# A change to a kernel

A Trainium2 kernel in raw Bass. Each change is traced through the code before it is run; then its result is given, and at the end why.

## The inputs

The reference program's inputs, by name, type and shape:

~~~text
x: float32 [12500, 128]
src: int32 [412500]
dst: int32 [412500]
edge_attr_64: float32 [412500, 64]
L0_gnn_W_in: float32 [128, 128]
L0_gnn_b_in: float32 [128]
L0_gnn_W_out: float32 [128, 128]
L0_gnn_b_out: float32 [128]
L0_gnn_w_ih: float32 [384, 256]
L0_gnn_w_hh: float32 [384, 128]
L0_gnn_b_ih: float32 [384]
L0_gnn_b_hh: float32 [384]
L1_gnn_W1: float32 [320, 128]
L1_gnn_b1: float32 [128]
L1_gnn_W2: float32 [128, 128]
L1_gnn_b2: float32 [128]
L1_gnn_Wa: float32 [64, 1]
L1_gnn_ba: float32 [1]
~~~

## The kernel

This version passes the check below. Parts that the changes do not touch are left out, as marked.

~~~python
import concourse.bass as bass
from concourse import mybir
import numpy as np
F32 = mybir.dt.float32
I32 = mybir.dt.int32
BF16 = mybir.dt.bfloat16
ALU = mybir.AluOpType
ACT = mybir.ActivationFunctionType
AXX = mybir.AxisListType.X
P = 128
N, D, E, BOND = 12500, 128, 412500, 64
NB = -(-N // P)
# ... lines 13 to 16 left out
TP = 125
# ... lines 18 to 20 left out
HALF = RING // 2
# ... lines 22 to 52 left out
PT = 10
# ... lines 54 to 80 left out
        self.engine, self.sem, self.base, self.turn, self.per, self.n = engine, sem, 0, 0, 0, 0
# ... lines 82 to 95 left out
    def wait(self, mark=None):
# ... lines 97 to 104 left out
class Core:
    def __init__(self, nc, ins, out):
# ... lines 107 to 110 left out
        self.iota = self.consts[:, 0:P]
# ... lines 112 to 116 left out
        self.before = sb("before", [P, P], BF16)
        self.after = sb("after", [P, P], BF16)
# ... lines 119 to 138 left out
        self.ba = sb("ba", [P, 1])
        self.sum_out = self.p3_flat[:, 0:(NB + 1) * (D + 1)].rearrange("p (b d) -> p b d", d=D + 1)
        self.spare = self.p3_flat[:, (NB + 1) * (D + 1):(NB + 1) * XW]
        self.bank = [nc.alloc_psum_tensor(f"bank{n}", [P, 512], F32) for n in range(8)]
        self.iota_p = self.bank[7][:, 0:P]
# ... lines 144 to 162 left out
        self.s_w = nc.alloc_semaphore("weights_in")
# ... lines 164 to 166 left out
    def sem(self, name):
        self.stage_sems.append(self.nc.alloc_semaphore(name))
        return self.stage_sems[-1]
# ... lines 170 to 177 left out
def load_constants_and_count(c):
# ... lines 179 to 188 left out
    after = scratch[:, 7000:7000 + TT // 2].bitcast(BF16)
# ... lines 190 to 197 left out
    cross, counts = c.bank[0][0:CG * HU, 0:CG * HV], c.bank[1][0:HU, 0:HV]
# ... lines 199 to 203 left out
    with nc.Block() as block:
# ... lines 205 to 223 left out
        def _(act):
            act.dma_start(c.consts[:, :], ins["consts"]).then_inc(s_const, 16)
            for n, name, width, part in ((W_IN, "W_in", D, P), (W_OUT, "W_out", D, P), (W_IH1, "w_ih1", 3 * D, P),
                                         (W_IH2, "w_ih2", 3 * D, P), (W_HH, "w_hh", 3 * D, P), (W_1A, "W1a", D, P),
                                         (W_1B, "W1b", D, P), (W_2, "W2", D, P), (W_1C, "W1c", D, BOND)):
                act.dma_start(c.weight(n, width, part), ins[name]).then_inc(c.s_w, 16)
            act.dma_start(c.w[0:BOND, W_A * D:W_A * D + 1], ins["Wa"]).then_inc(c.s_w, 16)
            for n, name, width in ((B_IH, "b_ih", 3 * D), (B_HH, "b_hh", 3 * D), (B_1, "b1", D)):
                act.dma_start(c.rows[0:1, n * D:n * D + width], ins[name]).then_inc(c.s_w, 16)
            act.dma_start(c.b2[:, :], ins["b2"].to_broadcast([P, D])).then_inc(c.s_w, 16)
            act.dma_start(c.ba[:, :], ins["ba"].to_broadcast([P, 1])).then_inc(c.s_w, 16)
            act.wait_ge(s_pads, 1)
            for edges in c.edges:
                act.dma_start(edges[SIDE:SIDE + QUADROWS, :].rearrange("(p k) r -> p k r", k=QW),
                             blank.unsqueeze(1).to_broadcast([P, QW, REC])).then_inc(s_out, 16)
# ... lines 239 to 254 left out
        def _(dve):
# ... lines 256 to 265 left out
            nc.vector.tensor_copy(c.iota_b[:, :], c.iota).then_inc(s_z, 1)
            dve.wait_ge(s_ids[1], 32)
            with dve.Fori(0, HSTEPS // 2) as i:
                step.loop(i, 4)
                for n in range(2):
# ... lines 271 to 274 left out
                    for dig, hot, width in ((digits[0], us[n], HU), (digits[1], vs[n], HV)):
                        nc.vector.tensor_tensor(
                            hot, dig.unsqueeze(2).to_broadcast([TP, HC, width]),
                            c.iota[0:TP, 0:width].unsqueeze(1).to_broadcast([TP, HC, width]),
                            ALU.is_equal).then_inc(s_dig, 1)
# ... lines 280 to 289 left out
            nc.vector.tensor_copy(c.flag[:, 0:1], c.bank[2][0:1, 0:1]).then_inc(s_cs, 1)
            nc.vector.tensor_scalar(c.flag[:, 1:2], c.bank[2][0:1, 0:1], 1.0, float(E + P), ALU.min, ALU.mult).then_inc(s_cs, 1)
            dve.wait_ge(s_cs, 3)
        @block.tensor
        def _(pe):
            pe.sem_inc(s_cnt, 1)
            pe.wait_ge(s_z, 8)
            nc.tensor.matmul(cross, zero16[:, 0:1].to_broadcast([TP, CG * HU]),
                             zero16[:, 0:1].to_broadcast([TP, CG * HV]), start=True, stop=False)
# ... lines 299 to 306 left out
            nc.tensor.matmul(cross, zero16[:, 0:1].to_broadcast([TP, CG * HU]),
                             zero16[:, 0:1].to_broadcast([TP, CG * HV]), start=False, stop=True).then_inc(s_cntd, 1)
# ... lines 309 to 314 left out
            nc.tensor.matmul(c.bank[2][0:1, 0:1], viol, c.ones_f[0:TP, 0:1], start=True, stop=True).then_inc(s_flag, 1)
def make_slot_tables(c, jobs, label, scratch):
# ... lines 317 to 325 left out
    with nc.Block() as block:
        @block.sync
        def _(sp):
            for k, (row, slotno, tables, col, limit, shift_by) in enumerate(jobs):
# ... lines 330 to 332 left out
                sp.dma_start(cnt, c.cnt_dram[row:row + 1, :].to_broadcast([P, BK])).then_inc(s_in, 16)
# ... lines 334 to 341 left out
        def _(dve):
            step = Chain(dve, s_step)
            step.link(nc.vector.memset(zero, 0.0))
            for k, (row, slotno, tables, col, limit, shift_by) in enumerate(jobs):
# ... lines 346 to 358 left out
                step.link(nc.vector.tensor_tensor(grid, upto.unsqueeze(1).to_broadcast([P, sg, BK]),
                                                  slotno.unsqueeze(2).to_broadcast([P, sg, BK]), ALU.is_le))
                step.link(nc.vector.reduce_sum(past, grid, AXX))
                step.link(nc.vector.tensor_tensor(grid, grid, tmp.unsqueeze(1).to_broadcast([P, sg, BK]), ALU.mult))
# ... lines 363 to 377 left out
def sort_by_dst(c):
    nc = c.nc
    s_step, s_h, s_rank, s_pos = c.sem("sort_steps"), c.sem("sort_hot"), c.sem("sort_ranks"), c.sem("sort_positions")
    s_run, s_go, s_bond = c.sem("sort_run_in"), c.sem("sort_go"), c.sem("sort_bonds_in")
    s_sc, s_bsc = c.sems("sort_scattered", PT), c.sems("sort_bonds_scattered", PT)
    pairs = c.pairs()
    pair = c.small[0:TP, 0:2 * PT].bitcast(I32).rearrange("p (k b) -> p k b", k=PT)
# ... lines 385 to 389 left out
    ranks, totals = c.bank[0][0:TP, 0:NB], c.bank[1][0:TP, 0:NB]
# ... lines 391 to 395 left out
    with nc.Block() as block:
        @block.sync
        def _(sp):
            sp.dma_start(run, c.run_dram[0:1, 0:NB].to_broadcast([TP, NB])).then_inc(s_run, 16)
            sp.wait_ge(s_run, 16)
        @block.vector
        def _(dve):
            unsorted = nc.vector.value_load(c.flag[0:1, 0:1], min_val=0, max_val=E)
            with dve.If(unsorted > 0):
                step = Chain(dve, s_step)
                dve.wait_ge(s_run, 16)
                with dve.Fori(0, TU) as i:
# ... lines 408 to 411 left out
                    step.link(nc.vector.tensor_copy(pair, pairs[:, bass.ds(i * PT, PT), :]))
                    for k in range(PT):
                        step.link(nc.vector.tensor_scalar(hi_i, pair[:, k, 1:2], 7, None, ALU.logical_shift_right))
                        step.link(nc.vector.tensor_copy(hi, hi_i))
                        nc.vector.tensor_scalar(hot, c.iota_b[0:TP, 0:NB], hi, None, ALU.is_equal).then_inc(s_h, 1)
# ... lines 417 to 434 left out
        def _(pool):
            unsorted = nc.gpsimd.value_load(c.flag[0:1, 0:1], min_val=0, max_val=E)
            with pool.If(unsorted > 0):
                with pool.Fori(0, TU) as i:
                    for k in range(PT):
                        pool.wait_ge(s_bsc[k], 16 * i)
                    pool.sem_inc(s_go, 1)
                    pool.dma_start(bond, bonds[:, bass.ds(i * (PT * BOND), PT * BOND)]).then_inc(s_bond, 16)
                    pool.wait_ge(s_bond, 16 * i + 16)
                    for k in range(PT):
                        pool.wait_ge(s_pos, i * PT + k + 1)
                        pool.sem_inc(s_go, 1)
                        pool.indirect_dma_start(
                            out=c.ids_d, out_offset=bass.IndirectOffsetOnAxis(ap=pos[:, k:k + 1], axis=0),
                            in_=pair[:, k, :], in_offset=None).then_inc(s_sc[k], 16)
# ... lines 450 to 460 left out
def list_ids_by_slot(c):
# ... lines 462 to 472 left out
    turned = [[c.bank[2 * k + n][:, 0:W] for n in range(2)] for k in range(2)]
    runs = c.ids_d
    grouped = lambda ap: ap.rearrange("p (g k) -> p g k", k=HALF)
    with nc.Block() as block:
        @block.sync
        def _(sp):
            with nc.allow_non_contiguous_dma(reason="one start per partition"):
                sp.dma_start(starts, c.d_tables[0].rearrange("o (s p) -> p (o s)", p=P)).then_inc(s_tab, 16)
            sp.dma_start(blocks, c.d_tables[2].to_broadcast([P, SCOLS])).then_inc(s_tab, 16)
# ... lines 482 to 544 left out
def sum_in_first(c):
    nc = c.nc
    s_tab, s_ready, s_zero, s_go = c.sem("p_tables"), c.sem("p_iota"), c.sem("p_zeroed"), c.sem("p_go")
    s_ids, s_g = c.sems("p_ids_in", LOOK), c.sems("p_gathered", DEEP)
    s_hot, s_digits, s_agg, s_acc = c.sem("p_hot"), c.sem("p_digit_hot"), c.sem("p_summed"), c.sem("p_added")
    s_digits_read, s_counted, s_cross = c.sem("p_digits_read"), c.sem("p_counted"), c.sem("p_cross_copied")
    s_cnt, s_out = c.sem("p_counts"), c.sem("p_counts_out")
    s_x = c.sem("p_x_in")
# ... lines 553 to 568 left out
    cross = [c.bank[4 + s][0:HALF * HU, 0:HALF * HV] for s in range(2)]
    counts = c.bank[6][0:HU, 0:2 * HV]
    with nc.Block() as block:
# ... lines 572 to 595 left out
        def _(dve):
            nc.vector.tensor_copy(c.iota_p, c.iota).then_inc(s_ready, 1)
            nc.vector.memset(gath[:, :, D:W], 1.0).then_inc(s_zero, 1)
            nc.vector.memset(c.p3_x[:, NB - 1:NB + 1, :], 0.0).then_inc(s_zero, 1)
            dve.wait_ge(s_zero, 2)
            dve.wait_ge(s_ready, 1)
            def mark(i, g, ahead=0):
# ... lines 603 to 605 left out
                nc.vector.tensor_tensor(hot[g % 2], local.unsqueeze(2).to_broadcast([P, HALF, P]),
                                        c.iota_p.unsqueeze(1).to_broadcast([P, HALF, P]), ALU.is_equal).then_inc(s_hot, 1)
                dve.wait_ge(s_digits_read, u + 1)
                for hot_d, plane, width in ((his[g % 2], SRC_HI, HU), (los[g % 2], SRC_LO, HV)):
                    for s in range(2):
                        digit = ids[g][:, plane + 4 * s, :].bitcast(I32)
                        nc.vector.tensor_tensor(hot_d[:, s, :, :], digit.unsqueeze(2).to_broadcast([P, HALF, width]),
                                                c.iota_p[:, 0:width].unsqueeze(1).to_broadcast([P, HALF, width]),
                                                ALU.is_equal).then_inc(s_digits, 1)
            def turn(i):
                for g in range(LOOK):
# ... lines 617 to 619 left out
                    for k in range(HALF):
                        r, cols = k // 2, slice(k % 2 * W, (k % 2 + 1) * W)
                        if k % 2 == 0:
                            dve.wait_ge(s_agg, u * PAIRS + (GRPS * PAIRS + r + 1))
                        to = c.acc[:, bass.ds(blocks[k], 1), :].rearrange("p o d -> p (o d)")
                        dve.wait_ge(s_acc, u * HALF + (k + 2 * BANKS))
                        nc.vector.tensor_tensor(to, c.bank[r % BANKS][:, cols], to, ALU.add).then_inc(s_acc, 1)
# ... lines 627 to 638 left out
        def _(act):
            act.wait_ge(s_zero, 2)
            act.dma_start(c.p3_x[:, 0:NB - 1, :], c.ins["x"][0:(NB - 1) * P, :].rearrange("(b p) d -> p b d", p=P)).then_inc(s_x, 16)
            act.dma_start(c.p3_x[0:LAST, NB - 1, :], c.ins["x"][(NB - 1) * P:N, :]).then_inc(s_x, 16)
# ... lines 643 to 650 left out
            act.wait_ge(s_x, 32)
            act.wait_ge(c.s_xpad, 16)
        @block.gpsimd
        def _(pool):
            pool.wait_ge(s_zero, 2)
            with pool.Fori(0, TURNS_P) as i:
                for g in range(LOOK):
                    u = i * LOOK + g
                    pool.wait_ge(s_ids[g], 32 * i + 32)
                    pool.wait_ge(s_agg, u * PAIRS + PAIRS)
                    pool.sem_inc(s_go, 1)
# ... lines 662 to 668 left out
        def _(pe):
            pe.sem_inc(s_digits_read, 2)
            pe.sem_inc(s_agg, GRPS * PAIRS)
            pe.sem_inc(s_acc, 2 * BANKS)
            pe.wait_ge(s_zero, 2)
            def count(u, g):
                pe.wait_ge(s_digits, u * 4 + 4)
                for s in range(2):
                    last = nc.tensor.matmul(cross[s], his[g % 2][:, s, :, :].rearrange("p k d -> p (k d)"),
                                            los[g % 2][:, s, :, :].rearrange("p k d -> p (k d)"),
                                            start=False, stop=False, skip_group_check=True)
                last.then_inc(s_digits_read, 1)
            def blank(start):
                for s in range(2):
                    last = nc.tensor.matmul(cross[s], c.zeros_b[:, 0:1].to_broadcast([P, HALF * HU]),
                                            c.zeros_b[:, 0:1].to_broadcast([P, HALF * HV]),
                                            start=start, stop=not start, skip_group_check=True)
                return last
            blank(True)
            with pe.Fori(0, TURNS_P) as i:
                for g in range(LOOK):
                    u = i * LOOK + g
                    count(u, g)
                    pe.wait_ge(s_hot, u + 1)
                    for r in range(PAIRS):
                        pe.wait_ge(s_acc, u * HALF + (2 * r + 2))
                        for k in range(2 * r, 2 * r + 2):
                            at = g % GRPS * HALF + k
                            pe.wait_ge(s_g[at], 32 * i + 16 * (g // GRPS + 1))
                            last = nc.tensor.matmul(c.bank[r % BANKS][:, k % 2 * W:(k % 2 + 1) * W], hot[g % 2][:, k, :],
                                                    gath[:, at, :], start=True, stop=True)
                        last.then_inc(s_agg, 1)
            blank(False).then_inc(s_counted, 1)
            pe.wait_ge(s_cross, 2)
            for s in range(2):
                for t in range(HALF):
                    last = nc.tensor.matmul(counts[:, s * HV:(s + 1) * HV], c.ident[0:HALF * HU, t * HU:(t + 1) * HU],
                                            cross_s[s][:, t * HV:(t + 1) * HV], start=(t == 0), stop=(t == HALF - 1),
                                            skip_group_check=True)
            last.then_inc(s_counted, 1)
def sort_records(c):
    nc = c.nc
    s_tab, s_run, s_first, s_go = c.sem("r_tables"), c.sem("r_run_in"), c.sem("r_first"), c.sem("r_go")
    s_ids, s_bond, s_sc = c.sems("r_ids_in", GRPS), c.sems("r_bonds_in", DEEP), c.sems("r_scattered", DEEP)
    s_hot, s_t, s_tc = c.sem("r_hot"), c.sem("r_turned"), c.sem("r_turned_copied")
    s_rank, s_read, s_x, s_xv, s_pos = (c.sem("r_ranks"), c.sem("r_ranks_read"), c.sem("r_x_done"),
# ... lines 715 to 733 left out
    ranks = c.bank[0][:, 0:QUAD * BK1].rearrange("p (k b) -> p k b", k=QUAD)
    turned = [c.bank[1 + n][:, 0:QUAD * P // 2].bitcast(BF16).rearrange("p (k b) -> p k b", k=QUAD) for n in range(2)]
    found = [c.bank[3 + n][:, :].rearrange("p (k d) -> p k d", k=QUAD) for n in range(2)]
    with nc.Block() as block:
        @block.sync
        def _(sp):
# ... lines 740 to 748 left out
            sp.dma_start(c.blk_s[:, 0:Q_COLS], c.q_tables[2].to_broadcast([P, Q_COLS])).then_inc(s_tab, 16)
# ... lines 750 to 777 left out
        def _(dve):
            nc.vector.memset(rec[:, :, REC - 1], 1.0).then_inc(s_first, 1)
            dve.wait_ge(s_first, 1)
            def decode(i, g, ahead=0):
# ... lines 782 to 784 left out
                nc.vector.tensor_tensor(hot[g % 2], ids[g][:, 0, :].unsqueeze(2).to_broadcast([P, HALF, P]),
                                        c.iota_p.unsqueeze(1).to_broadcast([P, HALF, P]), ALU.is_equal).then_inc(s_hot, 1)
                nc.vector.tensor_tensor(hist[g % 2], ids[g][:, 1, :].bitcast(I32).unsqueeze(2).to_broadcast([P, HALF, BK1]),
                                        c.iota_p[:, 0:BK1].unsqueeze(1).to_broadcast([P, HALF, BK1]),
                                        ALU.is_equal).then_inc(s_hot, 1)
# ... lines 790 to 807 left out
        def _(pe):
            pe.sem_inc(s_xv, 4)
            pe.wait_ge(s_run, 32)
            def count(weights, j, q):
                hot_src = hist[q // 2 % 2][:, QUAD * q % HALF + j, :]
                return nc.tensor.matmul(ranks[:, j, :], weights[:, :], hot_src, start=False, stop=False,
                                        skip_group_check=True)
            def add_total(first, last, j, q):
                hot_src = hist[q // 2 % 2][:, QUAD * q % HALF + j, :]
                return nc.tensor.matmul(ranks[:, first:last, :], c.ones[:, :],
                                        hot_src.unsqueeze(1).to_broadcast([P, last - first, BK1]),
                                        start=False, stop=False, skip_group_check=True)
            def turn_hot(i, q):
                pe.wait_ge(s_hot, i * QUADS + (2 * (q // 2) + 1))
# ... lines 822 to 825 left out
            def rank(i, q):
                pe.wait_ge(s_hot, i * QUADS + (2 * (q // 2) + 2))
# ... lines 828 to 838 left out
            def find(i, q):
                blocks = slot_values(c, mybir.EngineType.PE, D_BLOCKS, i * DEEP + QUAD * q, QUAD)
                pe.wait_ge(s_tc, i * QUADS + (q + 3))
                pe.wait_ge(s_xv, i * (2 * QUADS) + 2 * (q + 1))
                for j in range(QUAD):
                    x = c.p3_x[:, bass.ds(blocks[j], 1), :].rearrange("p o d -> p (o d)")
                    last = nc.tensor.matmul(found[q % 2][:, j, :], hot_t[q % 2][:, j, :], x, start=True, stop=True,
                                            skip_group_check=True)
                last.then_inc(s_x, 1)
            pe.sem_inc(s_tc, 2)
            turn_hot(0, 0)
            for s in range(2):
                nc.tensor.matmul(ranks, c.ones_f[0:1, :], run[:, s, :].unsqueeze(1).to_broadcast([1, QUAD, BK1]),
                                 start=True, stop=False, skip_group_check=True)
                with pe.Fori(s * (TURNS_R // 2), (s + 1) * (TURNS_R // 2)) as i:
                    for q in range(QUADS):
                        rank(i, q)
                        turn_hot(i + (q + 1) // QUADS, (q + 1) % QUADS)
                        find(i, q)
                        catch_up(i, q)
        @block.scalar
        def _(act):
# ... lines 861 to 864 left out
            with act.Fori(0, TURNS_R) as i:
                for q in range(QUADS):
# ... lines 867 to 870 left out
                    act.wait_ge(s_hot, i * QUADS + (2 * (q // 2) + 2))
                    both = rec[:, ks, 0:2 * IDS].rearrange("p k (h w) -> p k h w", h=2)[:, :, :, 0:2]
                    nc.scalar.copy(both, ids[q // 2][:, 2:4, QUAD * q % HALF:QUAD * q % HALF + QUAD]
                                   .rearrange("p j k -> p k j").unsqueeze(2).to_broadcast([P, QUAD, 2, 2])).then_inc(s_xv, 1)
                    act.wait_ge(s_x, i * QUADS + (q + 1))
                    nc.scalar.copy(rec[:, ks, XS:XS + D], found[q % 2]).then_inc(s_xv, 1)
        @block.gpsimd
        def _(pool):
            pool.wait_ge(s_first, 1)
            for s in range(2):
                with pool.Fori(s * (TURNS_R // 2), (s + 1) * (TURNS_R // 2)) as i:
                    for q in range(QUADS):
                        pool.wait_ge(s_pos, i * QUADS + (q + 1))
                        pool.wait_ge(s_xv, i * (2 * QUADS) + (2 * q + 6))
                        pool.sem_inc(s_go, 1)
# ... lines 886 to 891 left out
def sum_rest(c):
    nc = c.nc
    s_zero, s_step, s_go = c.sem("s_zeroed"), c.sem("s_steps"), c.sem("s_go")
# ... lines 895 to 910 left out
    in_bank = [c.bank[n] for n in range(IN_BANKS)]
    out_bank = [c.bank[IN_BANKS + n][:, 0:W] for n in range(QPS)]
    with nc.Block() as block:
# ... lines 914 to 940 left out
        def _(dve):
            step = Chain(dve, s_step)
            nc.vector.memset(gath[:, :, D:W], 1.0).then_inc(s_zero, 1)
            nc.vector.memset(c.sum_out, 0.0).then_inc(s_zero, 1)
            dve.wait_ge(s_zero, 2)
            def prepare_in(i, g, ahead=0):
                a, b = g % 2 * HALF, (g % 2 + 1) * HALF
                dve.wait_ge(s_ids[g], 16 * i + (16 * ahead + 16))
                nc.vector.tensor_tensor(hot_in[:, a:b, :], ids[g][:, 1, :].unsqueeze(2).to_broadcast([P, HALF, P]),
                                        c.iota_p.unsqueeze(1).to_broadcast([P, HALF, P]), ALU.is_equal).then_inc(s_hot_in, 1)
            def prepare_out(i, g, h, ahead=0):
# ... lines 952 to 954 left out
                step.link(nc.vector.tensor_tensor(
                    lo.rearrange("p (j k) -> p j k", k=QW), win[:, g % 2 * QPS + a:g % 2 * QPS + b, :, 0],
                    c.blk_s[:, bass.ds(i * (LOOK * QPS) + ((g + LOOK * ahead) * QPS + a), b - a)]
                    .unsqueeze(2).to_broadcast([P, b - a, QW]), ALU.subtract))
                nc.vector.tensor_tensor(hot_out[:, a * QW:b * QW, :], lo.unsqueeze(2).to_broadcast([P, (b - a) * QW, P]),
                                        c.iota_p.unsqueeze(1).to_broadcast([P, (b - a) * QW, P]),
                                        ALU.is_equal).then_inc(s_hot_out, 1)
# ... lines 962 to 997 left out
        def _(pool):
            pool.wait_ge(s_zero, 2)
            with pool.Fori(0, QSTEPS // LOOK) as i:
                for g in range(LOOK):
                    pool.wait_ge(s_ids[g], 16 * i + 16)
                    pool.wait_ge(s_agg_in, i * (LOOK * PAIRS) + PAIRS * (g + 1))
                    pool.sem_inc(s_go, 1)
# ... lines 1005 to 1011 left out
        def _(pe):
# ... lines 1013 to 1016 left out
            pe.wait_ge(s_zero, 2)
# ... lines 1018 to 1048 left out
def node_update(c):
    nc, ins = c.nc, c.ins
    s_go, s_tab = c.sem("go3"), c.sem("n_tables")
    s_in, s_step, s_t, s_tc = c.sems("n_in", XSLOTS), c.sem("n_steps"), c.sem("n_transposed"), c.sem("n_copied")
    s_zero, s_col, s_fold, s_folded = c.sem("n_zeroed"), c.sem("n_bias_in"), c.sem("n_folds"), c.sem("n_folds_copied")
# ... lines 1054 to 1072 left out
    bias, rest = place(4 * D, 3), place(4 * D, 3)
# ... lines 1074 to 1093 left out
    turned, gates, cand = c.bank[0:2], c.bank[2:4], c.bank[4:6]
# ... lines 1095 to 1097 left out
    with nc.Block() as block:
        @block.sync
        def _(sp):
            sp.wait_ge(s_zero, 4)
# ... lines 1102 to 1108 left out
            sp.dma_start(c.blk_s[:, :], c.s_tables[2].to_broadcast([P, S_COLS])).then_inc(s_tab, 16)
# ... lines 1110 to 1140 left out
        def _(dve):
            step = Chain(dve, s_step)
            nc.vector.memset(col_in, 0.0).then_inc(s_zero, 1)
            nc.vector.memset(col_out, 0.0).then_inc(s_zero, 1)
            nc.vector.memset(third, 0.0).then_inc(s_zero, 1)
            dve.wait_ge(s_zero, 3)
            nc.vector.memset(third[:, 2:3], 1.0).then_inc(s_zero, 1)
            nc.vector.memset(has, 1.0).then_inc(s_zero, 1)
            step.mark(nc.vector.tensor_scalar(rc_in, c.acc[:, :, D], 1.0, None, ALU.max))
            step.mark(nc.vector.tensor_scalar(rc_out, c.sum_out[:, :, D], 1.0, None, ALU.max))
            dve.wait_ge(s_zero, 5)
            for k, sums in enumerate((c.acc, c.sum_out)):
                nc.vector.tensor_scalar(has[:, :, :, k], sums[:, :, D:W].to_broadcast([P, NB + 1, 3]), 1.0, None,
# ... lines 1154 to 1158 left out
            nc.vector.tensor_copy(c.weight(W_IH1, 3 * D), c.bank[0][:, 0:3 * D]).then_inc(s_folded, 1)
            nc.vector.tensor_copy(c.weight(W_IH2, 3 * D), c.bank[1][:, 0:3 * D]).then_inc(s_folded, 1)
            step.mark(nc.vector.tensor_copy(bias[:, 0:3 * D], c.bank[2][0:3, 0:3 * D]))
            step.link(nc.vector.tensor_copy(bias[:, 3 * D:4 * D], c.bank[3][0:3, 0:D]))
            nc.vector.tensor_copy(piece[0], bias).then_inc(s_bias, 1)
            nc.vector.tensor_copy(b1_piece[0], row(B_1)).then_inc(s_bias, 1)
            dve.wait_ge(s_bias, 2)
            step.mark(nc.vector.tensor_tensor(rest, bias, piece[0], ALU.subtract))
# ... lines 1167 to 1173 left out
            def gru(i, j):
# ... lines 1175 to 1184 left out
                dve.sem_inc(s_go, 1)
                step.link(nc.vector.bn_stats(st, y))
                dve.sem_inc(s_go, 1)
# ... lines 1188 to 1213 left out
        def _(pe):
            pe.wait_ge(c.s_w, 15 * 16)
            pe.wait_ge(s_zero, 4)
            pe.wait_ge(s_col, 32)
            nc.tensor.matmul(c.bank[0][:, 0:3 * D], c.weight(W_IN), c.weight(W_IH1, 3 * D), start=True, stop=True)
            nc.tensor.matmul(c.bank[1][:, 0:3 * D], c.weight(W_OUT), c.weight(W_IH2, 3 * D), start=True, stop=True)
            nc.tensor.matmul(c.bank[2][:, 0:3 * D], col_in, c.weight(W_IH1, 3 * D), start=True, stop=False,
                             skip_group_check=True)
            nc.tensor.matmul(c.bank[2][:, 0:3 * D], col_out, c.weight(W_IH2, 3 * D), start=False, stop=False,
                             skip_group_check=True)
            nc.tensor.matmul(c.bank[2][:, 0:2 * D], third, row(B_HH, 2 * D), start=False, stop=False,
                             skip_group_check=True)
            nc.tensor.matmul(c.bank[2][:, 0:3 * D], third, row(B_IH, 3 * D), start=False, stop=True,
                             skip_group_check=True)
            nc.tensor.matmul(c.bank[3][:, 0:D], third, row(B_HH + 2), start=True, stop=True).then_inc(s_fold, 1)
# ... lines 1229 to 1246 left out
            def gate(i, j):
# ... lines 1248 to 1251 left out
                nc.tensor.matmul(gates[n][:, 0:3 * D], in_t, c.weight(W_IH1, 3 * D), start=True, stop=False,
                                 skip_group_check=True)
                nc.tensor.matmul(gates[n][:, 0:3 * D], out_t, c.weight(W_IH2, 3 * D), start=False, stop=False,
                                 skip_group_check=True)
                nc.tensor.matmul(gates[n][:, 0:2 * D], x_t, c.weight(W_HH, 2 * D), start=False, stop=False,
                                 skip_group_check=True)
                nc.tensor.matmul(gates[n][:, 0:3 * D], has_t[n], rows9[:, 0:3 * D], start=False, stop=True,
                                 skip_group_check=True)
# ... lines 1260 to 1277 left out
            def products(g):
                pe.wait_ge(s_htc, g + 1)
                if g >= 2:
                    pe.wait_ge(s_high, g - 1)
                    pe.wait_ge(s_q, g - 1)
                to_p, to_q = c.bank[2 + g % 2], c.bank[4 + g % 2]
                nc.tensor.matmul(by_block(to_p, g), c.ones[0:3, :], b1_rows.unsqueeze(1).to_broadcast([3, len(blocks(g)), D]),
                                 start=True, stop=False, skip_group_check=True)
                for k in range(len(blocks(g))):
                    cols = slice(k * D, (k + 1) * D)
                    nc.tensor.matmul(to_p[:, cols], hT[g % 2][:, cols], c.weight(W_1A), start=False,
                                     stop=(k == len(blocks(g)) - 1), skip_group_check=True)
                    last = nc.tensor.matmul(to_q[:, cols], hT[g % 2][:, cols], c.weight(W_1B), start=True, stop=True,
                                            skip_group_check=True)
                last.then_inc(s_pq, 1)
            transpose(0)
            for g in range(G):
                if g + 1 < G:
                    transpose(g + 1)
                products(g)
        @block.scalar
        def _(act):
            def scale(b, n):
                act.wait_ge(s_t, b + 1)
                for to, sums, rc in ((m_in[n], c.acc, rc_in), (m_out[n], c.sum_out, rc_out)):
                    nc.scalar.activation(to, flat(sums[:, bass.ds(b, 1), 0:D]), ACT.Copy,
# ... lines 1304 to 1315 left out
            def gate(i, j, ahead):
                n, b = j % 2, i * TURN + j
                if ahead > 0:
                    copy(b + 1, 1 - n)
                if ahead > 1:
                    scale(b + 2, n)
                act.wait_ge(s_gate, b + 3)
                nc.scalar.activation(rz[n], gates[n][:, 0:2 * D], ACT.Sigmoid).then_inc(s_sig, 1)
                act.wait_ge(s_pre, b + 3)
                nc.scalar.activation(t3, t2, ACT.Tanh).then_inc(s_tanh, 1)
            with act.Fori(0, TURNS_N - 1) as i:
                for j in range(TURN):
                    gate(i, j, 2)
            for j in range(TURN):
                gate(TURNS_N - 1, j, TURN - 1 - j)
            act.wait_ge(s_var, NB + 2)
            nc.scalar.activation(rstd, rstd, ACT.Sqrt).then_inc(s_std, 1)
            def copy_h(g):
                act.wait_ge(s_ht, g + 1)
                if g >= 2:
                    act.wait_ge(s_pq, g - 1)
                nc.scalar.copy(hT[g % 2][:, 0:size(g)], turned[g % 2][:, 0:size(g)]).then_inc(s_htc, 1)
            def take_products(g):
                act.wait_ge(s_pq, g + 1)
                nc.scalar.copy(those(c.p3_x, g), by_block(c.bank[2 + g % 2], g)).then_inc(s_high, 1)
                if g >= 2:
                    act.wait_ge(s_qout[g % 2], 16 * (g // 2))
                nc.scalar.copy(q[g % 2][:, 0:size(g)], c.bank[4 + g % 2][:, 0:size(g)]).then_inc(s_q, 1)
            copy_h(0)
            for g in range(G):
                if g + 1 < G:
                    copy_h(g + 1)
                take_products(g)
def messages(c):
    nc, ins = c.nc, c.ins
    OCTS, PAIR, BANKS_M = 4, 2 * BOND, ((0, 3), (3, 6), (6, HALF))
    s_zero, s_wide, s_ld, s_g = c.sem("m_zeroed"), c.sem("m_wide_in"), c.sems("m_loaded", OCTS), c.sems("m_gathered", OCTS)
    s_idx, s_lo, s_hot, s_t, s_tc = (c.sem("m_index"), c.sem("m_local"), c.sem("m_onehot"), c.sem("m_transposed"),
                                     c.sem("m_t_copied"))
    s_x, s_pre, s_w, s_msg, s_agg, s_acc = (c.sem("m_pre_done"), c.sem("m_pre_added"), c.sem("m_weights"), c.sem("m_msg"),
                                            c.sem("m_sum_done"), c.sem("m_added"))
    s_go = c.sem("m_go")
    EW, TURNS_M = HEAD + BOND, S_TURNS * RING // (OCTS * HALF)
    ALL = 16 * HALF
    beyond = c.p3_flat[:, (NB + 1) * D:(NB + 1) * XW]
    gath = [beyond[:, g * HALF * D:(g + 1) * HALF * D].rearrange("p (k d) -> p k d", d=D) for g in range(OCTS)]
    top = OCTS * HALF * D
    msg = [beyond[:, top + n * HALF * (D + 1):top + (n + 1) * HALF * (D + 1)].rearrange("p (k d) -> p k d", d=D + 1)
           for n in range(2)]
    assert top + 2 * HALF * (D + 1) <= (NB + 1) * (XW - D)
    edge = [c.part(g * HALF * EW, HALF * EW).rearrange("p (k r) -> p k r", r=2 * EW) for g in range(OCTS)]
    top = OCTS * HALF * EW
    onehot = [c.part(top + g * HALF * P, HALF * P).rearrange("p (k d) -> p k d", d=P) for g in range(OCTS)]
    top += OCTS * HALF * P
    hot_t = [c.part(top + n * HALF * P, HALF * P).rearrange("p (k d) -> p k d", d=P) for n in range(2)]
    top += 2 * HALF * P
    bond_t = [c.part(top + n * HALF // 2 * P, HALF // 2 * P).rearrange("p (k d) -> p k d", d=P) for n in range(2)]
    top += HALF * P
    wide = c.part(top, 2 * D)
    wide_a = c.part(top + 2 * D, 2)
    assert top + 2 * D + 2 <= RINGW
    lo = [c.small[:, 8 * g:8 * g + 8] for g in range(OCTS)]
# ... lines 1378 to 1384 stand in the diff
        def _(sp):
            sp.wait_ge(s_zero, 4)
            for n in range(2):
                sp.dma_start(wide[n * BOND:(n + 1) * BOND, n * D:(n + 1) * D], ins["W1c"]).then_inc(s_wide, 16)
                with nc.allow_non_contiguous_dma(reason="one value per partition"):
                    sp.dma_start(wide_a[n * BOND:(n + 1) * BOND, n:n + 1], ins["Wa"]).then_inc(s_wide, 16)
            for edges, first, last in ((c.edges[0], 0, A_TURNS // 2), (c.edges[1], A_TURNS // 2, TURNS_M + 1)):
                with sp.Fori(first, last) as i:
                    for g in range(OCTS):
                        m = i * OCTS + g
                        starts = slot_values(c, mybir.EngineType.SP, S_STARTS, m * HALF, HALF)
                        sp.wait_ge(s_t, m + (T_0 - OCTS + 1))
                        for k in range(HALF):
                            first_w = k % 2 * HEAD
                            sp.dma_start(edge[g][:, k // 2, k % 2 * EW:(k % 2 + 1) * EW],
                                         edges[bass.ds(starts[k], P), first_w:first_w + EW]).then_inc(s_ld[g], 16)
            for g in range(OCTS):
                sp.wait_ge(s_ld[g], ALL * (TURNS_M + 1))
        @block.vector
        def _(dve):
            nc.vector.memset(c.acc[:, :, :], 0.0).then_inc(s_zero, 1)
            nc.vector.memset(c.p3_x[:, NB, :], 0.0).then_inc(s_zero, 1)
            nc.vector.memset(wide, 0.0).then_inc(s_zero, 1)
            nc.vector.memset(wide_a, 0.0).then_inc(s_zero, 1)
            dve.wait_ge(s_zero, 4)
            def ids_of(g, n):
                return edge[g][:, :, n:2 * EW:2 * EW - HEAD]
            def find(i, g, ahead=0):
                dve.wait_ge(s_ld[g], ALL * i + ALL * (ahead + 1))
                nc.vector.tensor_scalar(gidx[g].rearrange("p (k h) -> p k h", h=2), ids_of(g, 1), float(N - 1), None,
                                        ALU.min).then_inc(s_idx, 1)
                local = lo[g].rearrange("p (k h) -> p k h", h=2)
                block = c.blk_s[:, bass.ds(i * (OCTS * HALF) + (ahead * OCTS + g) * HALF, HALF)]
                nc.vector.tensor_tensor(local, ids_of(g, 0), block.rearrange("p (k h) -> p k h", h=2),
                                        ALU.subtract).then_inc(s_lo, 1)
# ... lines 1420 to 1426 stand in the diff
                    dve.wait_ge(s_g[g], ALL * i + ALL * (ahead + 1))
                    rows = gath[g][:, QUAD * q:QUAD * (q + 1), :]
                    nc.vector.tensor_tensor(rows, x_bank[q][:, :].rearrange("p (k d) -> p k d", d=D), rows,
                                            ALU.add).then_inc(s_pre, 1)
            def add_sums(i, g):
                blocks = slot_values(c, mybir.EngineType.DVE, S_BLOCKS, i * (OCTS * HALF) + g * HALF, HALF)
                for r, (a, b) in enumerate(BANKS_M):
                    dve.wait_ge(s_agg, i * (3 * OCTS) + (AGG_0 + 3 * g + r + 1))
                    for k in range(a, b):
                        dst = c.acc[:, bass.ds(blocks[k], 1), :].rearrange("p o d -> p (o d)")
# ... lines 1437 to 1452 stand in the diff
        def _(pool):
            def gather(i, g):
                pool.wait_ge(s_idx, i * OCTS + (g + 1))
                pool.wait_ge(s_msg, i * (OCTS * HALF) + (MSG_0 - OCTS * HALF + HALF * (g + 1)))
                pool.sem_inc(s_go, 1)
                for k in range(HALF):
                    pool.indirect_dma_start(
                        out=gath[g][:, k, :], out_offset=None, in_=c.q_dram,
                        in_offset=bass.IndirectOffsetOnAxis(ap=gidx[g][:, k:k + 1], axis=0),
                    ).then_inc(s_g[g], 16)
            with pool.Fori(0, TURNS_M) as i:
                for g in range(OCTS):
                    gather(i, g)
            gather(TURNS_M, 0)
        @block.tensor
        def _(pe):
            for sem, first in ((s_x, X_0), (s_t, T_0), (s_tc, TC_0), (s_pre, PRE_0), (s_w, W_0), (s_msg, MSG_0),
                               (s_agg, AGG_0), (s_acc, ACC_0)):
                pe.sem_inc(sem, first)
            pe.wait_ge(s_zero, 4)
            pe.wait_ge(s_wide, 64)
            def transposes(i, g, ahead=0):
                m = ahead * OCTS + g
                pe.wait_ge(s_hot, i * OCTS + (m + 1))
                pe.wait_ge(s_tc, i * (2 * OCTS) + (TC_0 + 2 * m))
                pe.wait_ge(s_ld[g], ALL * i + ALL * (ahead + 1))
                for k in range(HALF):
                    hot = onehot[g][:, k, :].bitcast(BF16).rearrange("p (d h) -> p d h", h=2)[:, :, 1]
                    nc.tensor.transpose(t_bank[:, k, :], hot, c.ident_b[:, :])
                for k in range(HALF // 2):
                    last = nc.tensor.transpose(b_bank[:, k, :], edge[g][:, k, HEAD:HEAD + 2 * BOND], c.ident)
                last.then_inc(s_t, 1)
            def products(i, g, ahead=0):
                m, n = ahead * OCTS + g, g % 2
                pe.wait_ge(s_tc, i * (2 * OCTS) + (TC_0 + 2 * m + 2))
                pe.wait_ge(s_w, i * OCTS + (W_0 + m))
                for q in range(2):
                    blocks = slot_values(c, mybir.EngineType.PE, S_BLOCKS, i * (OCTS * HALF) + (m * HALF + QUAD * q), QUAD)
                    pe.wait_ge(s_pre, i * (2 * OCTS) + (PRE_0 + 2 * m - 1 + q))
                    for r in range(2):
                        pair = 2 * q + r
                        nc.tensor.matmul(w_bank[:, 2 * pair:2 * pair + 2], bond_t[n][:, pair, :], wide_a, start=True,
                                         stop=True, skip_group_check=True)
                        nc.tensor.matmul(x_bank[q][:, r * 2 * D:(r + 1) * 2 * D], bond_t[n][:, pair, :], wide,
                                         start=True, stop=False, skip_group_check=True)
                        for j in range(2 * r, 2 * r + 2):
                            p = c.p3_x[:, bass.ds(blocks[j], 1), :].rearrange("p o d -> p (o d)")
                            last = nc.tensor.matmul(x_bank[q][:, j * D:(j + 1) * D], hot_t[n][:, QUAD * q + j, :], p,
                                                    start=False, stop=True, skip_group_check=True)
                    last.then_inc(s_x, 1)
            def sum_up(i, g):
                for r, (a, b) in enumerate(BANKS_M):
                    pe.wait_ge(s_acc, i * (OCTS * HALF) + (ACC_0 - HALF + g * HALF + b))
                    pe.wait_ge(s_msg, i * (OCTS * HALF) + (MSG_0 + g * HALF + b))
                    for k in range(a, b):
                        last = nc.tensor.matmul(sums[r][:, (k - a) * (D + 1):(k - a + 1) * (D + 1)], onehot[g][:, k, :],
                                                msg[g % 2][:, k, :], start=True, stop=True, skip_group_check=True)
                    last.then_inc(s_agg, 1)
            transposes(0, 0)
            transposes(0, 1)
# ... lines 1513 to 1520 stand in the diff
            def copies(i, g, ahead=0):
                m, n = ahead * OCTS + g, g % 2
                act.wait_ge(s_t, i * OCTS + (T_0 + m + 1))
                act.wait_ge(s_x, i * (2 * OCTS) + (X_0 - 2 + 2 * m))
                nc.scalar.copy(hot_t[n], t_bank).then_inc(s_tc, 1)
                nc.scalar.copy(bond_t[n], b_bank).then_inc(s_tc, 1)
            def message(i, g):
                n = g % 2
                act.wait_ge(s_agg, i * (3 * OCTS) + (AGG_0 - 3 + 3 * g))
                act.wait_ge(s_x, i * (2 * OCTS) + (X_0 + 2 * g + 2))
                nc.scalar.activation(msg[n][:, :, D], w_bank, ACT.Sigmoid, bias=c.ba[:, :]).then_inc(s_w, 1)
                act.wait_ge(s_w, i * OCTS + (W_0 + g + 1))
                for q in range(2):
                    act.wait_ge(s_pre, i * (2 * OCTS) + (PRE_0 + 2 * g + q + 1))
                    for k in range(QUAD * q, QUAD * (q + 1)):
                        nc.scalar.activation(msg[n][:, k, 0:D], gath[g][:, k, :], ACT.Relu,
                                             scale=msg[n][:, k, D:D + 1]).then_inc(s_msg, 1)
            copies(0, 0)
            copies(0, 1)
            with act.Fori(0, TURNS_M) as i:
                for g in range(OCTS):
                    message(i, g)
                    copies(i, (g + 2) % OCTS, (g + 2) // OCTS)
def finish(c):
    nc = c.nc
    FOUR, CHUNK = 4, 5
    GROUPS_F = -(-NB // FOUR)
    CHUNKS = GROUPS_F // CHUNK
    assert CHUNKS * CHUNK == GROUPS_F
    HB = 14
    s_h, s_t, s_tc, s_m = c.sems("f_h_in", NB // HB), c.sem("f_turned"), c.sem("f_turned_copied"), c.sem("f_products")
    s_a, s_y, s_st, s_ag = c.sem("f_added"), c.sem("f_y"), c.sem("f_stats"), c.sem("f_moments")
    s_var, s_std, s_rec, s_nm = c.sem("f_var"), c.sem("f_std"), c.sem("f_rstd"), c.sem("f_shift")
    s_o, s_out = c.sem("f_norm"), c.sem("f_out")
    y = c.p3_flat[:, 0:NB * D].rearrange("p (b d) -> p b d", d=D)
    sums_t = [c.part(n * FOUR * P, FOUR * P) for n in range(2)]
    top = 2 * FOUR * P
    stats = [c.part(top + n * 32, 6 * FOUR).rearrange("p (j k) -> p j k", k=6) for n in range(2)]
    top += 64
    mv = c.part(top, 2 * NB).rearrange("p (b k) -> p b k", k=2)
    rstd, shift = c.part(top + 2 * NB, NB), c.part(top + 3 * NB, NB)
    turned, product = c.bank[0:2], c.bank[2:6]
    blocks = lambda g: range(FOUR * g, min(FOUR * (g + 1), NB))
    upto = lambda g: min(FOUR * (g + 1), NB)
    chunk = lambda k: slice(FOUR * CHUNK * k, min(FOUR * CHUNK * (k + 1), NB))
    with nc.Block() as block:
        @block.sync
        def _(sp):
            for k in range(NB // HB):
                sp.dma_start(y[:, k * HB:(k + 1) * HB, :],
                             c.h_dram[k * HB * P:(k + 1) * HB * P, :].rearrange("(b p) d -> p b d", p=P)).then_inc(s_h[k], 16)
            for k in range(CHUNKS):
                b = chunk(k)
                sp.wait_ge(s_o, b.stop)
                whole = min(b.stop, NB - 1)
                sp.dma_start(c.out[b.start * P:whole * P, :].rearrange("(b p) d -> p b d", p=P),
                             y[:, b.start:whole, :]).then_inc(s_out, 16)
            sp.dma_start(c.out[(NB - 1) * P:N, :], y[0:LAST, NB - 1, :]).then_inc(s_out, 16)
            sp.wait_ge(s_out, 16 * (CHUNKS + 1))
        @block.tensor
        def _(pe):
            def transposes(g):
                if g >= 2:
# ... lines 1584 to 1589 left out
            for g in range(GROUPS_F):
# ... lines 1591 to 1593 left out
                for j, b in enumerate(blocks(g)):
                    last = nc.tensor.matmul(product[g % 4][:, j * D:(j + 1) * D], sums_t[g % 2][:, j * P:(j + 1) * P],
                                            c.weight(W_2), start=True, stop=True, skip_group_check=True)
# ... lines 1597 to 1600 left out
        def _(act):
            def normalise(g):
                k = g // CHUNK
                act.wait_ge(s_nm, k + 1)
                for b in blocks(g):
                    nc.scalar.activation(y[:, b, :], y[:, b, :], ACT.Identity, scale=rstd[:, b:b + 1],
                                         bias=shift[:, b:b + 1]).then_inc(s_o, 1)
# ... lines 1608 to 1687 left out
def kernel(x, src, dst, edge_attr_64, L0_gnn_W_in, L0_gnn_b_in, L0_gnn_W_out, L0_gnn_b_out, L0_gnn_w_ih,
# ... lines 1689 to 1698 left out
    arrays = {
# ... lines 1700 to 1704 left out
        "b2": a(L1_gnn_b2)[None], "ba": a(L1_gnn_ba)[None],
# ... lines 1706 to 1714 left out
~~~

## The check

Each version is built for the chip and then run in the instruction-level simulator with its race detector on. The run must end, and the outputs must be finite and agree with the reference within bounds. A version can fail by a data race, a semaphore race, a deadlock, NaN or inf, wrong values, a read of memory that it has not written, or a refusal by the build. The simulator fills memory that was never written with NaN and refuses most reads of bytes that still belong to an earlier tile.

## Change 1, to the kernel above

~~~diff
--- before.py
+++ after.py
@@ -1378,7 +1378,8 @@
     gidx = [c.small[:, 64 + 8 * g:72 + 8 * g].bitcast(I32) for g in range(OCTS)]
     t_bank = c.bank[0][:, :].bitcast(BF16).rearrange("p (k d) -> p k d", d=P)
     b_bank = c.bank[1][:, :].rearrange("p (k d) -> p k d", d=P)
-    x_bank, w_bank, sums = c.bank[2:4], c.bank[4][:, 0:HALF], c.bank[5:8]
+    x_bank, w_bank = c.bank[2:4], c.bank[4][:, 0:HALF]
+    sums = [c.bank[5][:, :], c.bank[6][:, :], c.bank[7][:, P:4 * P]]
     X_0, T_0, TC_0, PRE_0, W_0, MSG_0, AGG_0, ACC_0 = 4, OCTS, 2, 2, 1, OCTS * HALF, 6, HALF
     with nc.Block() as block:
         @block.sync
@@ -1420,7 +1421,7 @@
             def mark_src(i, g, ahead=0):
                 dve.wait_ge(s_lo, i * OCTS + (ahead * OCTS + g + 1))
                 nc.vector.tensor_tensor(onehot[g], lo[g].unsqueeze(2).to_broadcast([P, HALF, P]),
-                                        c.iota.unsqueeze(1).to_broadcast([P, HALF, P]), ALU.is_equal).then_inc(s_hot, 1)
+                                        c.iota_p.unsqueeze(1).to_broadcast([P, HALF, P]), ALU.is_equal).then_inc(s_hot, 1)
             def add_gathered(i, g, ahead=0):
                 for q in range(2):
                     dve.wait_ge(s_x, i * (2 * OCTS) + (X_0 + 2 * (ahead * OCTS + g) + q + 1))
@@ -1437,16 +1438,16 @@
                         dve.wait_ge(s_acc, i * (OCTS * HALF) + (ACC_0 + g * HALF + k))
                         nc.vector.tensor_tensor(dst, sums[r][:, (k - a) * (D + 1):(k - a + 1) * (D + 1)], dst,
                                                 ALU.add).then_inc(s_acc, 1)
+            for g in range(4):
+                find(0, g)
             for g in range(3):
-                find(0, g)
-            for g in range(2):
                 mark_src(0, g)
             add_gathered(0, 0)
             with dve.Fori(0, TURNS_M) as i:
                 for g in range(OCTS):
-                    mark_src(i, (g + 2) % OCTS, (g + 2) // OCTS)
-                    find(i, (g + 3) % OCTS, (g + 3) // OCTS)
                     add_gathered(i, (g + 1) % OCTS, (g + 1) // OCTS)
+                    mark_src(i, (g + 3) % OCTS, (g + 3) // OCTS)
+                    find(i, g, 1)
                     add_sums(i, g)
             dve.wait_ge(s_acc, ACC_0 + S_TURNS * RING)
         @block.gpsimd
@@ -1513,8 +1514,8 @@
             products(0, 0)
             with pe.Fori(0, TURNS_M) as i:
                 for g in range(OCTS):
+                    products(i, (g + 1) % OCTS, (g + 1) // OCTS)
                     transposes(i, (g + 2) % OCTS, (g + 2) // OCTS)
-                    products(i, (g + 1) % OCTS, (g + 1) // OCTS)
                     sum_up(i, g)
         @block.scalar
         def _(act):
~~~

### Trace

1. Hunks in order.
 - Hunk 1: `sums[2]` shrinks from all of bank 7 to `c.bank[7][:, P:4 * P]`, columns 128 to 511. Banks 5 and 6 stay whole.
 - Hunk 2: `mark_src` reads `c.iota_p` (bank 7, columns 0 to 127, PSUM) instead of `c.iota` (SBUF).
 - Hunk 3: the DVE prologue does four finds and three marks. The loop becomes add_gathered(g+1), mark_src(g+3), find(g+4), add_sums(g). Touches `lo`, `gidx`, `onehot`, s_idx, s_lo, s_hot.
 - Hunk 4: PE does products(g+1) before transposes(g+2).

2. Does the smaller `sums[2]` still hold its data? `BANKS_M` gives r=2 the range (6, HALF). HALF is 8, since `lo` has 8 columns. Two blocks of D+1 = 129 make 258 columns out of 384, in bank 7 columns 128 to 385. This misses iota_p's bytes and stays within one bank.

3. Is the operand legal? VectorE may read PSUM, and `lo[g]` is in SBUF, so only one input is PSUM. The writer is `tensor_copy(c.iota_p, c.iota)` in sum_in_first. Whether a later stage uses columns 0 to 127 of bank 7 is partly in left-out lines (node_update 1095 to 1097), so survival up to messages is not settled here.

4. Does mark_src three groups ahead overwrite live `onehot`? At m, mark_src(m+3) writes `onehot[(m+3) % 4]`, last held by m-1. Its readers are transposes(m-1) and sum_up(m-1). At m=5, add_sums(4) ran earlier on DVE and waited for s_agg at AGG_0 + 3*4 + 3 = 21, which is all three increments of sum_up(4). That wait closes it; PE's transposes(4) preceded that sum_up and its matmuls complete in order.

5. Does find(m+4) overwrite live `gidx` or `lo`? `gidx[g]` is read by gather m; add_gathered(m) in the preceding trip waited for all of `s_g[g]`. `lo[g]` was read by mark_src(m), three trips back; transposes(m) waited on s_hot for that mark, products(m) follows it on PE, and add_gathered(m) waited on s_x for products(m). Before mark_src(0,3), s_lo is 4 and its wait is 4. At m=1, find(4) has made s_lo 5 and mark_src(4) waits for 5. Closed.

6. Are the edge loads available? Load 4 waits for s_t = 4 + (4-4+1) = 5, the first transposes, which come in the PE prologue. Last find: group 4*TURNS_M+3, with s_ld at ALL*(TURNS_M+1); SP loads through `TURNS_M + 1`. The load waits for s_t = 4*TURNS_M+4, which is 4*TURNS_M transposes, reached. The extra eight `blk_s` columns depend on S_COLS, not printed.

7. Does the PE reorder deadlock? products(g+1) needs copies(g+1), made in ACT's preceding trip, and s_w = 1+(g+1), which is message(g)'s sigmoid. That sigmoid needs products(g) and sum_up(g-2), both already issued. Its s_pre waits need add_gathered(g), from the preceding DVE trip. transposes(g+2) needs mark g+2, done one trip earlier, and copies(g+1). add_gathered(g+1) needs only products(g+1), now first. No cycle.

8. Can PE write bank 7 while DVE reads iota_p? At g=1, DVE runs add_gathered(2), mark_src(4), find(5), add_sums(1). PE runs products(2), transposes(3), sum_up(1).
 - After products(2) both proceed. transposes(3) waits for s_hot = 4, which is marks 0 to 3, finished in the trip before; it does not wait for mark 4.
 - sum_up(1), r=2, waits for s_acc = 8-8+8+8 = 16. ACC_0 is 8, so this means eight adds, all of add_sums(0), earlier than mark_src(4).
 - It waits for s_msg = 32+8+8 = 48, sixteen messages. message(1) rests on s_pre = 2+2+2 = 6, add_gathered(1), also earlier.
 - In the other direction, mark_src(4) waits only for s_lo; add_gathered(2)'s s_x wait covers products(2), before sum_up(1) on PE.
 So the matmul writing bank 7 columns 128 to 385 and the vector read of columns 0 to 127 have no order. Both span 128 partitions.

9. Do disjoint columns make that safe? No: the Trainium skill's PSUM page states that a TensorE write and a VectorE read in the same bank and quadrant collide even at disjoint columns, with an error and wrong data, and says to guard by bank. Before the change, mark_src read SBUF, while bank 7 passed between PE and DVE under s_agg and s_acc. The same pair recurs for every later group; the prologue marks are safe.

10. Weighing: the counts, slots and progress close. The PSUM bank conflict on bank 7 between mark_src(m+3) and sum_up(m) stands from the first trips and needs no particular data. Possible loss of iota_p before this stage is unproved and ranks below. The forecast is a data race by bank conflict; the remaining doubt is whether the detector tracks banks or bytes.

Verdict before the run: it fails with a data race (chance of passing: 13 in 100).

### Result

The version failed with a data race.

~~~text
PsumBankConflict: PSUM bank conflict (core 0): PE WRITE(bank7) and the earlier DVE READ(bank7) both use PSUM bank 7, partitions 0-31, and nothing orders them: the earlier instruction is DVE instruction #16010 and engine PE is only synchronized with DVE instructions through #16007.
Prior Instruction I-15204 : DVE TensorTensor wait:S[m_local]>=R[DVE_tmp_15201] out=[dt.float32@ring_set+5184:[[10528, 128], [1, 1024]]] in=[dt.float32@small_set+24:[[512, 128], [1, 8], [0, 128]], dt.float32@bank7_set:[[512, 128], [0, 8], [1, 128]]] op=AluOpType.is_equal  update:S[m_onehot]++1
Current Instruction I-16192 :  PE Matmult wait:S[m_msg]>=R[PE_tmp_16189] out=[dt.float32@bank7_set+128:[[512, 128], [1, 129]]] in=[dt.float32@p3_set+17542:[[19008, 128], [1, 129]], dt.float32@ring_set+2880:[[10528, 128], [1, 128]]] start_tensor_calc=True stop_tensor_calc=True tile_size=(128, 128) tile_position=(0, 0) 
~~~

## Trying a fix

Steps 8 and 9 found it. I-15204 is `mark_src(0, 3)` reading `c.iota_p` in bank 7; I-16192 is the first matmul of `sum_up(0, 0)` with r = 2, k = 6. PE knows DVE only through #16007, not #16010. `sum_up(m)` needs a wait for mark m+3.

~~~diff
--- before.py
+++ after.py
@@ -1503,4 +1503,5 @@
                     last.then_inc(s_x, 1)
             def sum_up(i, g):
+                pe.wait_ge(s_hot, i * OCTS + (g + 4))
                 for r, (a, b) in enumerate(BANKS_M):
                     pe.wait_ge(s_acc, i * (OCTS * HALF) + (ACC_0 - HALF + g * HALF + b))
~~~

Mark m+3 raises `s_hot` to m+4, so `sum_up(m)` follows that read; `add_sums(m)` already holds mark m+4 behind the bank 7 matmuls. Mark m+3 needs `products(m+1)`, issued earlier on PE, and no sum of m, so no cycle appears. The remaining risks are whether `c.iota_p` survives the left-out lines of `node_update` and whether `S_COLS` covers the eight further columns. They leave a moderate doubt. Chance of passing: 77 in 100.

The patched version passed the check.

The run confirms the order that the new wait gives, with right values in the simulator; the patched version was not run on a chip. The fault is cured, but with more order than needed: the wait stands before all three banks of `sum_up`, while only r = 2 touches bank 7. `sum_up(m)` gives up its overlap with mark m+3, and the rest of the change stays.

## Why change 1 failed

The deciding rule is on the Trainium skill's PSUM page: two engines on one bank and quadrant collide even at disjoint columns, so `P:4 * P` separates bytes only. Before the change the marks read `c.iota` in SBUF, and s_agg and s_acc passed bank 7 between the sums and the adds. On a chip, overlapping accesses would raise PSUM_COLLISION and can return wrong reads, so the fault is real; whether they overlap is not run.

The trace in hindsight. Step 8 decided it, and step 9 gave the rule. Step 8's numbers recount for g=1 of the first trip: s_hot 4, s_acc 16, s_msg 48, s_pre 6. The report shows the same conflict one group earlier. Step 7 is wrong that `add_gathered(g+1)` needs only `products(g+1)`: it also waits on `s_g` for gather g+1. That gather needs find g+1 and the messages through g-3, all of earlier trips, so the step's result that there is no cycle holds. The report settles step 10's doubt: the checker tracks bank and partitions, since the columns are disjoint. The patched version still reads `c.iota_p` and keeps `find(i, g, 1)`, and it passed. That bears out, in the simulator, that the constant of step 3 survives up to `messages` and that the extra `blk_s` columns of step 6 are sound, though the lines that make it so are left out.

To carry over. When an operand moves from SBUF into a PSUM bank, check that each access to it is ordered, in both directions, against every access that another engine makes to that bank and quadrant, reads included; disjoint columns do not help.
